# A change to a kernel

A Trainium2 kernel in Tile. Each change is traced through the code before it is run; then its result is given, and at the end why.

## The reference

~~~python
import numpy as np
import jax
import jax.numpy as jnp
def _softmax(x, axis=-1):
    return jax.nn.softmax(x, axis=axis)
def _gelu(x):
    return jax.nn.gelu(x, approximate=True)
def _silu(x):
    return jax.nn.silu(x)
def _sigmoid(x):
    return jax.nn.sigmoid(x)
def _layernorm(x, axis=-1, eps=1e-05):
    m = jnp.mean(x, axis=axis, keepdims=True)
    v = jnp.var(x, axis=axis, keepdims=True)
    return (x - m) / jnp.sqrt(v + eps)
def _scatter_add(tgt, idx, src, axis=0):
    return tgt.at[idx].add(src)
def _segment_sum(src, seg, n):
    return jax.ops.segment_sum(src, seg, n)
kernel_name = 'mk_prb_d1_jaxref_r4_046dae'
def setup_inputs(seed: int=0):
    np.random.seed(seed)
    _w = jnp.asarray
    def _L0_attn_setup():
        import jax, jax.numpy as jnp
        import numpy as np
        D_MODEL = 1024
        N_HEADS = 32
        HEAD_DIM = D_MODEL // N_HEADS
        CLIP_QKV = 8.0
        ALIBI_BIAS_MAX = 8.0
        LN_EPS = 1e-05
        def _alibi_slopes(n_heads: int, bias_max: float) -> jnp.ndarray:
            next_pow2 = 2 ** int(np.ceil(np.log2(n_heads)))
            m = np.arange(1, next_pow2 + 1, dtype=np.float32) * (bias_max / next_pow2)
            slopes = 1.0 / np.power(2.0, m)
            if next_pow2 != n_heads:
                slopes = np.concatenate([slopes[1::2], slopes[::2]])[:n_heads]
            return jnp.asarray(slopes)
        def _layer_norm(x, w, b):
            mu = jnp.mean(x, axis=-1, keepdims=True)
            var = jnp.mean(jnp.square(x - mu), axis=-1, keepdims=True)
            return (x - mu) * jax.lax.rsqrt(var + LN_EPS) * w + b
        key = jax.random.key(seed)
        ks = jax.random.split(key, 3)
        B, S = (1, 512)
        hidden_states = jax.random.normal(ks[0], (B, S, D_MODEL), dtype=jnp.float32)
        Wqkv = jax.random.normal(ks[1], (3 * D_MODEL, D_MODEL), dtype=jnp.float32) * 0.02
        Wout = jax.random.normal(ks[2], (D_MODEL, D_MODEL), dtype=jnp.float32) * 0.02
        return {'hidden_states': hidden_states, 'Wqkv': Wqkv, 'q_ln_w': jnp.ones((D_MODEL,), jnp.float32), 'q_ln_b': jnp.zeros((D_MODEL,), jnp.float32), 'k_ln_w': jnp.ones((D_MODEL,), jnp.float32), 'k_ln_b': jnp.zeros((D_MODEL,), jnp.float32), 'Wout': Wout}
    _L0_attn_in = _L0_attn_setup()
    def _L0_ffn_setup():
        import jax, jax.numpy as jnp
        import numpy as np
        def binarize_weight(W):
            alpha = jnp.mean(jnp.abs(W), axis=tuple(range(1, W.ndim)), keepdims=True)
            return alpha * jnp.sign(W)
        key = jax.random.key(seed)
        k1, k2, k3 = jax.random.split(key, 3)
        B, S, D_IN, D_OUT = (4, 512, 1024, 1024)
        x = jax.random.normal(k1, (B, S, D_IN), dtype=jnp.float32)
        weight_real = jax.random.normal(k2, (D_OUT, D_IN), dtype=jnp.float32)
        bias = jax.random.normal(k3, (D_OUT,), dtype=jnp.float32)
        return {'x': x, 'weight_real': weight_real, 'bias': bias}
    _L0_ffn_in = _L0_ffn_setup()
    _d = {'L0_attn_hidden_states': _L0_attn_in['hidden_states'], 'L0_attn_Wqkv': _L0_attn_in['Wqkv'], 'L0_attn_q_ln_w': _L0_attn_in['q_ln_w'], 'L0_attn_q_ln_b': _L0_attn_in['q_ln_b'], 'L0_attn_k_ln_w': _L0_attn_in['k_ln_w'], 'L0_attn_k_ln_b': _L0_attn_in['k_ln_b'], 'L0_attn_Wout': _L0_attn_in['Wout'], 'L0_ffn_weight_real': _L0_ffn_in['weight_real'], 'L0_ffn_bias': _L0_ffn_in['bias']}
    _x0 = _d['L0_attn_hidden_states']
    _d['L0_attn_hidden_states'] = jax.random.normal(jax.random.fold_in(jax.random.key(seed), 1), (2, 1024, 1024), dtype=_x0.dtype)
    del _x0
    return _d
def reference(L0_attn_hidden_states, L0_attn_Wqkv, L0_attn_q_ln_w, L0_attn_q_ln_b, L0_attn_k_ln_w, L0_attn_k_ln_b, L0_attn_Wout, L0_ffn_weight_real, L0_ffn_bias):
    def _L0_attn_ref(hidden_states, Wqkv, q_ln_w, q_ln_b, k_ln_w, k_ln_b, Wout):
        import jax, jax.numpy as jnp
        import numpy as np
        D_MODEL = 1024
        N_HEADS = 32
        HEAD_DIM = D_MODEL // N_HEADS
        CLIP_QKV = 8.0
        ALIBI_BIAS_MAX = 8.0
        LN_EPS = 1e-05
        def _alibi_slopes(n_heads: int, bias_max: float) -> jnp.ndarray:
            next_pow2 = 2 ** int(np.ceil(np.log2(n_heads)))
            m = np.arange(1, next_pow2 + 1, dtype=np.float32) * (bias_max / next_pow2)
            slopes = 1.0 / np.power(2.0, m)
            if next_pow2 != n_heads:
                slopes = np.concatenate([slopes[1::2], slopes[::2]])[:n_heads]
            return jnp.asarray(slopes)
        def _layer_norm(x, w, b):
            mu = jnp.mean(x, axis=-1, keepdims=True)
            var = jnp.mean(jnp.square(x - mu), axis=-1, keepdims=True)
            return (x - mu) * jax.lax.rsqrt(var + LN_EPS) * w + b
        B, S, _ = hidden_states.shape
        qkv = jnp.einsum('bsd,ed->bse', hidden_states, Wqkv)
        qkv = jnp.clip(qkv, -CLIP_QKV, CLIP_QKV)
        q, k, v = jnp.split(qkv, [D_MODEL, 2 * D_MODEL], axis=-1)
        q = _layer_norm(q, q_ln_w, q_ln_b)
        k = _layer_norm(k, k_ln_w, k_ln_b)
        q = q.reshape(B, S, N_HEADS, HEAD_DIM)
        k = k.reshape(B, S, N_HEADS, HEAD_DIM)
        v = v.reshape(B, S, N_HEADS, HEAD_DIM)
        scale = HEAD_DIM ** (-0.5)
        scores = jnp.einsum('bqhd,bkhd->bhqk', q, k) * scale
        slopes = _alibi_slopes(N_HEADS, ALIBI_BIAS_MAX)
        pos = jnp.arange(S)
        rel = (pos[None, :] - pos[:, None]).astype(jnp.float32)
        scores = scores + slopes[None, :, None, None] * rel[None, None]
        causal = pos[None, :] <= pos[:, None]
        scores = jnp.where(causal[None, None], scores, jnp.float32(-1e+30))
        probs = jax.nn.softmax(scores, axis=-1)
        out = jnp.einsum('bhqk,bkhd->bqhd', probs, v).reshape(B, S, D_MODEL)
        return jnp.einsum('bsd,ed->bse', out, Wout)
    def _L0_ffn_ref(x, weight_real, bias):
        import jax, jax.numpy as jnp
        import numpy as np
        def binarize_weight(W):
            alpha = jnp.mean(jnp.abs(W), axis=tuple(range(1, W.ndim)), keepdims=True)
            return alpha * jnp.sign(W)
        W = binarize_weight(weight_real)
        return jnp.einsum('bsi,oi->bso', x, W) + bias
    x = L0_attn_hidden_states
    xn = _layernorm(x, axis=-1)
    x = x + _L0_attn_ref(xn, L0_attn_Wqkv, L0_attn_q_ln_w, L0_attn_q_ln_b, L0_attn_k_ln_w, L0_attn_k_ln_b, L0_attn_Wout) + _L0_ffn_ref(xn, L0_ffn_weight_real, L0_ffn_bias)
    return x
_drawn_inputs = setup_inputs
def setup_inputs(seed=0):
    import zlib
    import numpy as np
    out = dict(_drawn_inputs(seed))
    spreads = {'L0_attn_q_ln_w': (1.0, 0.6),
     'L0_attn_q_ln_b': (0.0, 0.8),
     'L0_attn_k_ln_w': (1.0, 0.6),
     'L0_attn_k_ln_b': (0.0, 0.8)}
    factors = {'L0_attn_Wqkv': 8.0, 'L0_attn_Wout': 8.0}
    for name, (base, spread) in spreads.items():
        noise = np.random.default_rng([zlib.crc32(name.encode()), seed]).standard_normal(out[name].shape)
        drawn = base * np.exp(spread * noise) if base else spread * noise
        out[name] = jnp.asarray(drawn.astype(out[name].dtype))
    for name, factor in factors.items():
        out[name] = (out[name] * factor).astype(out[name].dtype)
    return out
~~~

## The kernel

This version passes the check below.

~~~python
from contextlib import ExitStack
import concourse.bass as bass
import concourse.tile as tile
from concourse import mybir
from concourse.masks import make_identity
from concourse._compat import with_exitstack
FP = mybir.dt.float32
AF = mybir.ActivationFunctionType
ALU = mybir.AluOpType
AX = mybir.AxisListType
N_HEADS = 32
HEAD_DIM = 32
CLIP_QKV = 8.0
ALIBI_BIAS_MAX = 8.0
EPS = 1e-5
MASKED = -3.0e38
@with_exitstack
def parallel_block_kernel(
    ctx: ExitStack,
    tc: tile.TileContext,
    x: bass.AP,
    wqkv_t: bass.AP,
    q_w: bass.AP,
    q_b: bass.AP,
    k_w: bass.AP,
    k_b: bass.AP,
    wout_t: bass.AP,
    wffn_t: bass.AP,
    bias: bass.AP,
    out: bass.AP,
):
    nc = tc.nc
    B, S, D = x.shape
    P = 128
    NT = S // P
    NC = D // P
    HALF = 512
    NH2 = D // HALF
    HG = HALF // HEAD_DIM
    DT = 3
    QK_SCALE = HEAD_DIM ** (-0.5)
    slopes = [2.0 ** (-(h + 1) * ALIBI_BIAS_MAX / N_HEADS) for h in range(N_HEADS)]
    const = ctx.enter_context(tc.tile_pool(name="const", bufs=1))
    kv = ctx.enter_context(tc.tile_pool(name="kv", bufs=1))
    wpool = ctx.enter_context(tc.tile_pool(name="w", bufs=9))
    tok = ctx.enter_context(tc.tile_pool(name="tok", bufs=NT))
    resid = ctx.enter_context(tc.tile_pool(name="resid", bufs=NT))
    work = ctx.enter_context(tc.tile_pool(name="work", bufs=6))
    small = ctx.enter_context(tc.tile_pool(name="small", bufs=4))
    ps_mm = ctx.enter_context(tc.tile_pool(name="ps_mm", bufs=2, space=bass.MemoryType.PSUM))
    ps_tr = ctx.enter_context(tc.tile_pool(name="ps_tr", bufs=2, space=bass.MemoryType.PSUM))
    ps_o = ctx.enter_context(tc.tile_pool(name="ps_o", bufs=2, space=bass.MemoryType.PSUM))
    ident = const.tile([P, P], FP, tag="ident", name="ident")
    make_identity(nc, ident)
    mean_w = const.tile([P, P], FP, tag="mean_w", name="mean_w")
    nc.vector.memset(mean_w, 1.0 / D)
    eps_t = const.tile([P, 1], FP, tag="eps", name="eps_t")
    nc.vector.memset(eps_t, EPS)
    rel = const.tile([P, S], FP, tag="rel", name="rel")
    nc.gpsimd.iota(
        rel,
        pattern=[[1, S]],
        base=-(S - P),
        channel_multiplier=-1,
        allow_small_or_imprecise_dtypes=True,
    )
    nc.gpsimd.affine_select(
        out=rel,
        in_=rel,
        compare_op=ALU.is_ge,
        fill=MASKED,
        base=S - P,
        pattern=[[-1, S]],
        channel_multiplier=1,
    )
    lnp = const.tile([P, 4, NC], FP, tag="lnp", name="lnp")
    for j, src in enumerate((q_w, q_b, k_w, k_b)):
        nc.sync.dma_start(lnp[:, j, :], src)
    lnq = const.tile([P, 2, NC], FP, tag="lnq", name="lnq")
    nc.vector.tensor_scalar(lnq, lnp[:, 0:2, :], QK_SCALE, None, ALU.mult)
    def load_weights(src, e0, what):
        tiles = []
        for c in range(NC):
            w = wpool.tile([P, D], FP, tag="w", name=f"w_{what}_{c}")
            nc.sync.dma_start(w, src[c * P : (c + 1) * P, e0 : e0 + D])
            tiles.append(w)
        return tiles
    def project(lhs, w, what):
        ps = ps_mm.tile([P, D], FP, tag="mm", name=f"mm_{what}")
        for c in range(NC):
            for n in range(NH2):
                nc.tensor.matmul(
                    ps[:, n * HALF : (n + 1) * HALF],
                    lhs[:, c, :],
                    w[c][:, n * HALF : (n + 1) * HALF],
                    start=(c == 0),
                    stop=(c == NC - 1),
                )
        return ps
    def normalize(dst, src, what):
        stats = small.tile([P, NH2, 6], FP, tag="stats", name=f"stats_{what}")
        for n in range(NH2):
            nc.vector.bn_stats(stats[:, n, :], src[:, n * HALF : (n + 1) * HALF])
        mv = small.tile([P, 2], FP, tag="mv", name=f"mv_{what}")
        nc.vector.bn_aggr(mv, stats.rearrange("p n s -> p (n s)"))
        rstd = small.tile([P, 1], FP, tag="rstd", name=f"rstd_{what}")
        nc.scalar.activation(rstd, mv[:, 1:2], AF.Sqrt, bias=eps_t)
        nc.vector.reciprocal(rstd, rstd)
        nc.vector.tensor_scalar(dst, src, mv[:, 0:1], rstd, ALU.subtract, ALU.mult)
    def to_channels(src, put, what):
        for g in range(NC // 4):
            ps = ps_tr.tile([P, 4, P], FP, tag="tr", name=f"tr_{what}_{g}")
            for j in range(4):
                c = g * 4 + j
                nc.tensor.transpose(ps[:, j, :], src[:, c * P : (c + 1) * P], ident)
            put(g * 4, ps)
    for b in range(B):
        w_f = load_weights(wffn_t, 0, f"f{b}")
        bias_bc = work.tile([P, D], FP, tag="oT", name=f"bias_{b}", bufs=1)
        nc.gpsimd.dma_start(bias_bc, bias.partition_broadcast(P))
        xres = [
            resid.tile([P, D], FP, tag="resid", name=f"x_{b}_{t}") for t in range(NT)
        ]
        for t in range(NT):
            nc.gpsimd.dma_start(xres[t], x[b, t * P : (t + 1) * P, :])
        alpha = ps_mm.tile([P, D], FP, tag="mm", name=f"alpha_{b}")
        for c in range(NC):
            aw = work.tile([P, D], FP, tag="raw", name=f"absw_{b}_{c}")
            nc.scalar.activation(aw, w_f[c], AF.Abs)
            for n in range(NH2):
                nc.tensor.matmul(
                    alpha[:, n * HALF : (n + 1) * HALF],
                    mean_w,
                    aw[:, n * HALF : (n + 1) * HALF],
                    start=(c == 0),
                    stop=(c == NC - 1),
                )
        for c in range(NC):
            nc.scalar.activation(w_f[c], w_f[c], AF.Sign)
            nc.vector.tensor_tensor(w_f[c], w_f[c], alpha, ALU.mult)
        xnT = []
        def norm_tile(t):
            xn = work.tile([P, D], FP, tag="raw", name=f"xn_{b}_{t}")
            normalize(xn, xres[t], f"x{b}_{t}")
            xt = tok.tile([P, NC, P], FP, tag="tok", name=f"xnT_{b}_{t}")
            def put(c0, ps):
                if c0 == 0:
                    nc.scalar.copy(xt[:, c0 : c0 + 4, :], ps)
                else:
                    nc.vector.tensor_copy(xt[:, c0 : c0 + 4, :], ps)
            to_channels(xn, put, f"x{b}_{t}")
            xnT.append(xt)
            nc.gpsimd.tensor_tensor(xres[t], xres[t], bias_bc, ALU.add)
        norm_tile(0)
        for t in range(NT):
            if t + 1 < NT:
                norm_tile(t + 1)
            ps = project(xnT[t], w_f, f"f{b}_{t}")
            nc.vector.tensor_tensor(xres[t], xres[t], ps, ALU.add)
        kT = kv.tile([P, NC, S], FP, tag="kT", name=f"kT_{b}")
        v = kv.tile([P, NT, D], FP, tag="v", name=f"v_{b}")
        qT = []
        def qk_tokens(t, w, what):
            ps = project(xnT[t], w, f"{what}{b}_{t}")
            raw = work.tile([P, D], FP, tag="raw", name=f"{what}raw_{b}_{t}")
            nc.vector.tensor_scalar(raw, ps, -CLIP_QKV, CLIP_QKV, ALU.max, ALU.min)
            normalize(raw, raw, f"{what}{b}_{t}")
            return raw
        def k_channels(t, raw):
            def put(c0, ps):
                for j in range(4):
                    c = c0 + j
                    dst = kT[:, c, t * P : (t + 1) * P]
                    sc, bi = lnp[:, 2, c : c + 1], lnp[:, 3, c : c + 1]
                    affine(dst, ps[:, j, :], sc, bi, c0)
            to_channels(raw, put, f"k{b}_{t}")
        def q_channels(t, raw):
            qt = tok.tile([P, NC, P], FP, tag="tok", name=f"qT_{b}_{t}")
            qT.append(qt)
            def put(c0, ps):
                for j in range(4):
                    c = c0 + j
                    sc, bi = lnq[:, 0, c : c + 1], lnq[:, 1, c : c + 1]
                    affine(qt[:, c, :], ps[:, j, :], sc, bi, c0)
            to_channels(raw, put, f"q{b}_{t}")
        def affine(dst, src, sc, bi, c0):
            if c0 == 0:
                nc.scalar.activation(dst, src, AF.Identity, bias=bi, scale=sc)
            else:
                nc.vector.tensor_scalar(dst, src, sc, bi, ALU.mult, ALU.add)
        w_k = load_weights(wqkv_t, D, f"k{b}")
        w_v = load_weights(wqkv_t, 2 * D, f"v{b}")
        w_q = load_weights(wqkv_t, 0, f"q{b}")
        w_o = load_weights(wout_t, 0, f"o{b}")
        pending = None
        for t in range(NT):
            raw = qk_tokens(t, w_k, "k")
            if pending is not None:
                k_channels(*pending)
            pending = (t, raw)
        for t in range(NT):
            ps = project(xnT[t], w_v, f"v{b}_{t}")
            nc.vector.tensor_scalar(
                v[:, t, :], ps, -CLIP_QKV, CLIP_QKV, ALU.max, ALU.min
            )
            if pending is not None:
                k_channels(*pending)
                pending = None
        for t in range(NT):
            raw = qk_tokens(t, w_q, "q")
            if pending is not None:
                q_channels(*pending)
            pending = (t, raw)
        q_channels(*pending)
        state = {}
        def scores(i, h):
            c, r0 = h // 4, HEAD_DIM * (h % 4)
            L = (i + 1) * P
            ps = ps_mm.tile([P, S], FP, tag="mm", name=f"sc_{b}_{i}_{h}")
            for k0 in range(0, L, HALF):
                k1 = min(k0 + HALF, L)
                nc.tensor.matmul(
                    ps[:, k0:k1],
                    qT[i][r0 : r0 + HEAD_DIM, c, :],
                    kT[r0 : r0 + HEAD_DIM, c, k0:k1],
                    start=True,
                    stop=True,
                )
            pr = work.tile([P, S], FP, tag="raw", name=f"pr_{b}_{i}_{h}")
            nc.vector.scalar_tensor_tensor(
                pr[:, :L], rel[:, S - L :], slopes[h], ps[:, :L], ALU.mult, ALU.add
            )
            nmax = small.tile([P, 1], FP, tag="nmax", name=f"nmax_{b}_{i}_{h}")
            nc.vector.tensor_reduce(nmax, pr[:, :L], AX.X, ALU.max, negate=True)
            den = small.tile([P, 1], FP, tag="den", name=f"den_{b}_{i}_{h}")
            nc.scalar.activation(pr[:, :L], pr[:, :L], AF.Exp, bias=nmax, accum_out=den)
            state["pr", i, h] = pr, den
        def normalize_probs(i, h):
            pr, den = state["pr", i, h]
            L = (i + 1) * P
            rden = small.tile([P, 1], FP, tag="rden", name=f"rden_{b}_{i}_{h}")
            nc.vector.reciprocal(rden, den)
            nc.vector.tensor_scalar(pr[:, :L], pr[:, :L], rden, None, ALU.mult)
        def transpose_probs(i, h):
            pr, _ = state.pop(("pr", i, h))
            parts = []
            for g0 in range(0, i + 1, 4):
                n = min(4, i + 1 - g0)
                ps = ps_tr.tile([P, 4, P], FP, tag="tr", name=f"trp_{b}_{i}_{h}_{g0}")
                for j in range(n):
                    kc = g0 + j
                    nc.tensor.transpose(
                        ps[:, j, :], pr[:, kc * P : (kc + 1) * P], ident
                    )
                pT = work.tile([P, 4, P], FP, tag="pT", name=f"pT_{b}_{i}_{h}_{g0}", bufs=4)
                nc.scalar.copy(pT[:, :n, :], ps[:, :n, :])
                parts.append(pT)
            state["pT", i, h] = parts
        def weigh_values(i, h):
            hg, hh = h // HG, h % HG
            r0 = HEAD_DIM * (h % 4)
            parts = state.pop(("pT", i, h))
            if hh == 0:
                state["o", i, hg] = ps_o.tile(
                    [P, NC // NH2, P], FP, tag="o", name=f"o_{b}_{i}_{hg}"
                )
            po = state["o", i, hg]
            for kc in range(i + 1):
                nc.tensor.matmul(
                    po[r0 : r0 + HEAD_DIM, hh // 4, :],
                    v[:, kc, h * HEAD_DIM : (h + 1) * HEAD_DIM],
                    parts[kc // 4][:, kc % 4, :],
                    start=(kc == 0),
                    stop=(kc == i),
                )
            if hh == HG - 1:
                if hg == 0:
                    state["oT", i] = work.tile(
                        [P, NC, P], FP, tag="oT", name=f"oT_{b}_{i}", bufs=1
                    )
                g0 = hg * (NC // NH2)
                nc.vector.tensor_copy(
                    state["oT", i][:, g0 : g0 + NC // NH2, :],
                    state.pop(("o", i, hg)),
                )
        def finish(i, h):
            if h == N_HEADS - 1:
                ps = project(state.pop(("oT", i)), w_o, f"o{b}_{i}")
                nc.vector.tensor_tensor(xres[i], xres[i], ps, ALU.add)
                nc.gpsimd.dma_start(out[b, i * P : (i + 1) * P, :], xres[i])
        items = [(i, h) for i in range(NT) for h in range(N_HEADS)]
        stages = (
            (0, scores),
            (1, normalize_probs),
            (DT, transpose_probs),
            (DT + 1, weigh_values),
            (DT + 2, finish),
        )
        for n in range(len(items) + stages[-1][0]):
            for behind, stage in stages:
                if 0 <= n - behind < len(items):
                    stage(*items[n - behind])
_OUT = ((2, 1024, 1024), "float32")
def kernel(**inputs):
    import numpy as _np
    import concourse.bacc as _bacc
    import concourse.tile as _tile
    from concourse import mybir as _mybir
    from concourse.bass_utils import run_bass_kernel_spmd as _run
    def given(name):
        return _np.asarray(inputs[name])
    def columns(name):
        return _np.ascontiguousarray(given(name).reshape(-1, 128).T)
    def transposed(name):
        return _np.ascontiguousarray(given(name).T)
    laid = {
        "x": _np.ascontiguousarray(given("L0_attn_hidden_states")),
        "wqkv_t": transposed("L0_attn_Wqkv"),
        "q_w": columns("L0_attn_q_ln_w"),
        "q_b": columns("L0_attn_q_ln_b"),
        "k_w": columns("L0_attn_k_ln_w"),
        "k_b": columns("L0_attn_k_ln_b"),
        "wout_t": transposed("L0_attn_Wout"),
        "wffn_t": transposed("L0_ffn_weight_real"),
        "bias": _np.ascontiguousarray(given("L0_ffn_bias")),
    }
    nc = _bacc.Bacc("TRN2", target_bir_lowering=False, num_devices=1)
    arrays, args = {}, []
    for name, a in laid.items():
        arrays[f"in_{name}_dram"] = a
        args.append(
            nc.dram_tensor(
                f"in_{name}_dram", a.shape, _mybir.dt.from_np(a.dtype), kind="ExternalInput"
            ).ap()
        )
    shape, dtype = _OUT
    args.append(
        nc.dram_tensor(
            "out_dram", shape, _mybir.dt.from_np(_np.dtype(dtype)), kind="ExternalOutput"
        ).ap()
    )
    with _tile.TileContext(nc) as tc:
        parallel_block_kernel(tc, *args)
    r = _run(nc, [arrays], core_ids=[0])
    return r.results[0]["out_dram"]
~~~

## The check

Each version is built for the chip and then run in the instruction-level simulator with its race detector on. The run must end, and the outputs must be finite and agree with the reference within bounds. A version can fail by a data race, a semaphore race, a deadlock, NaN or inf, wrong values, a read of memory that it has not written, or a refusal by the build. The simulator fills memory that was never written with NaN and refuses most reads of bytes that still belong to an earlier tile. Tile gives a tile its slot at its first write; tiles of one tag take their slots in the order in which the code first writes them, while other ready work may be reordered; a deadlock over slots is found when the kernel is built.

## Change 1, to the kernel above

~~~diff
--- before.py
+++ after.py
@@ -5,6 +5,7 @@
 from concourse.masks import make_identity
 from concourse._compat import with_exitstack
 FP = mybir.dt.float32
+BF = mybir.dt.bfloat16
 AF = mybir.ActivationFunctionType
 ALU = mybir.AluOpType
 AX = mybir.AxisListType
@@ -14,6 +15,7 @@
 ALIBI_BIAS_MAX = 8.0
 EPS = 1e-5
 MASKED = -3.0e38
+LOWEST = -3.4e38
 @with_exitstack
 def parallel_block_kernel(
     ctx: ExitStack,
@@ -36,22 +38,26 @@
     NC = D // P
     HALF = 512
     NH2 = D // HALF
-    HG = HALF // HEAD_DIM
-    DT = 3
+    G = 4
+    NQB = S // HALF
+    LEAD = 3
     QK_SCALE = HEAD_DIM ** (-0.5)
     slopes = [2.0 ** (-(h + 1) * ALIBI_BIAS_MAX / N_HEADS) for h in range(N_HEADS)]
+    ctx.enter_context(tc.manual_schedule())
     const = ctx.enter_context(tc.tile_pool(name="const", bufs=1))
     kv = ctx.enter_context(tc.tile_pool(name="kv", bufs=1))
     wpool = ctx.enter_context(tc.tile_pool(name="w", bufs=9))
-    tok = ctx.enter_context(tc.tile_pool(name="tok", bufs=NT))
-    resid = ctx.enter_context(tc.tile_pool(name="resid", bufs=NT))
     work = ctx.enter_context(tc.tile_pool(name="work", bufs=6))
     small = ctx.enter_context(tc.tile_pool(name="small", bufs=4))
-    ps_mm = ctx.enter_context(tc.tile_pool(name="ps_mm", bufs=2, space=bass.MemoryType.PSUM))
-    ps_tr = ctx.enter_context(tc.tile_pool(name="ps_tr", bufs=2, space=bass.MemoryType.PSUM))
+    dram = ctx.enter_context(tc.tile_pool(name="dram", bufs=2, space=bass.MemoryType.DRAM))
+    ps_s = ctx.enter_context(tc.tile_pool(name="ps_s", bufs=6, space=bass.MemoryType.PSUM))
     ps_o = ctx.enter_context(tc.tile_pool(name="ps_o", bufs=2, space=bass.MemoryType.PSUM))
     ident = const.tile([P, P], FP, tag="ident", name="ident")
     make_identity(nc, ident)
+    ident_b = const.tile([P, P], BF, tag="ident_b", name="ident_b")
+    nc.vector.tensor_copy(ident_b, ident)
+    ones_b = const.tile([P, P], BF, tag="ones_b", name="ones_b")
+    nc.vector.memset(ones_b, 1.0)
     mean_w = const.tile([P, P], FP, tag="mean_w", name="mean_w")
     nc.vector.memset(mean_w, 1.0 / D)
     eps_t = const.tile([P, 1], FP, tag="eps", name="eps_t")
@@ -73,11 +79,44 @@
         pattern=[[-1, S]],
         channel_multiplier=1,
     )
+    pos = const.tile([P, G, NT], FP, tag="pos", name="pos")
+    nc.gpsimd.iota(
+        pos,
+        pattern=[[0, G * NQB], [P, NT // NQB]],
+        base=-(HALF // 2),
+        channel_multiplier=1,
+        allow_small_or_imprecise_dtypes=True,
+    )
+    NO = NT
+    off = const.tile([P, NO], FP, tag="off", name="off")
+    nc.gpsimd.iota(
+        off,
+        pattern=[[P, NO]],
+        base=-(NT - NT // NQB) * P - HALF // 2,
+        channel_multiplier=1,
+        allow_small_or_imprecise_dtypes=True,
+    )
+    kpos = const.tile([P, N_HEADS, NO], FP, tag="kpos", name="kpos")
+    steep = const.tile([P, N_HEADS, NT], FP, tag="steep", name="steep")
+    inv_q = const.tile([P, NC], FP, tag="inv_q", name="inv_q")
+    for h in range(N_HEADS):
+        nc.gpsimd.tensor_scalar(kpos[:, h, :], off, slopes[h], None, ALU.mult)
+        nc.vector.memset(steep[:, h, :], 1.0 / slopes[h])
+        r0 = HEAD_DIM * (h % G)
+        nc.vector.memset(
+            inv_q[r0 : r0 + HEAD_DIM, h // G : h // G + 1], QK_SCALE / slopes[h]
+        )
     lnp = const.tile([P, 4, NC], FP, tag="lnp", name="lnp")
     for j, src in enumerate((q_w, q_b, k_w, k_b)):
         nc.sync.dma_start(lnp[:, j, :], src)
     lnq = const.tile([P, 2, NC], FP, tag="lnq", name="lnq")
-    nc.vector.tensor_scalar(lnq, lnp[:, 0:2, :], QK_SCALE, None, ALU.mult)
+    for j in range(2):
+        nc.vector.tensor_tensor(lnq[:, j, :], lnp[:, j, :], inv_q, ALU.mult)
+    shift_b = [
+        const.tile([P, NT, P], BF, tag=f"shift{n}", name=f"shift_b{n}") for n in range(2)
+    ]
+    for n in range(2):
+        nc.gpsimd.memset(shift_b[n], 0.0)
     def load_weights(src, e0, what):
         tiles = []
         for c in range(NC):
@@ -85,18 +124,18 @@
             nc.sync.dma_start(w, src[c * P : (c + 1) * P, e0 : e0 + D])
             tiles.append(w)
         return tiles
-    def project(lhs, w, what):
-        ps = ps_mm.tile([P, D], FP, tag="mm", name=f"mm_{what}")
-        for c in range(NC):
-            for n in range(NH2):
-                nc.tensor.matmul(
-                    ps[:, n * HALF : (n + 1) * HALF],
-                    lhs[:, c, :],
+    def project(lhs, t, w, what, put):
+        for n in range(NH2):
+            ps = ps_s.tile([P, HALF], FP, tag="s", name=f"mm_{what}_{n}")
+            for c in range(NC):
+                nc.tensor.matmul(
+                    ps,
+                    lhs[:, c, t * P : (t + 1) * P],
                     w[c][:, n * HALF : (n + 1) * HALF],
                     start=(c == 0),
                     stop=(c == NC - 1),
                 )
-        return ps
+            put(n, ps)
     def normalize(dst, src, what):
         stats = small.tile([P, NH2, 6], FP, tag="stats", name=f"stats_{what}")
         for n in range(NH2):
@@ -109,85 +148,90 @@
         nc.vector.tensor_scalar(dst, src, mv[:, 0:1], rstd, ALU.subtract, ALU.mult)
     def to_channels(src, put, what):
         for g in range(NC // 4):
-            ps = ps_tr.tile([P, 4, P], FP, tag="tr", name=f"tr_{what}_{g}")
+            ps = ps_o.tile([P, 4, P], FP, tag="o", name=f"tr_{what}_{g}")
             for j in range(4):
                 c = g * 4 + j
                 nc.tensor.transpose(ps[:, j, :], src[:, c * P : (c + 1) * P], ident)
             put(g * 4, ps)
     for b in range(B):
         w_f = load_weights(wffn_t, 0, f"f{b}")
-        bias_bc = work.tile([P, D], FP, tag="oT", name=f"bias_{b}", bufs=1)
+        bias_bc = work.tile([P, D], FP, tag="bias_bc", name=f"bias_{b}", bufs=1)
         nc.gpsimd.dma_start(bias_bc, bias.partition_broadcast(P))
-        xres = [
-            resid.tile([P, D], FP, tag="resid", name=f"x_{b}_{t}") for t in range(NT)
+        part = dram.tile([S, D], FP, tag="part", name=f"part_{b}")
+        alpha = [
+            ps_s.tile([P, HALF], FP, tag="s", name=f"alpha_{b}_{n}") for n in range(NH2)
         ]
-        for t in range(NT):
-            nc.gpsimd.dma_start(xres[t], x[b, t * P : (t + 1) * P, :])
-        alpha = ps_mm.tile([P, D], FP, tag="mm", name=f"alpha_{b}")
         for c in range(NC):
             aw = work.tile([P, D], FP, tag="raw", name=f"absw_{b}_{c}")
             nc.scalar.activation(aw, w_f[c], AF.Abs)
             for n in range(NH2):
                 nc.tensor.matmul(
-                    alpha[:, n * HALF : (n + 1) * HALF],
+                    alpha[n],
                     mean_w,
                     aw[:, n * HALF : (n + 1) * HALF],
                     start=(c == 0),
                     stop=(c == NC - 1),
                 )
-        for c in range(NC):
-            nc.scalar.activation(w_f[c], w_f[c], AF.Sign)
-            nc.vector.tensor_tensor(w_f[c], w_f[c], alpha, ALU.mult)
-        xnT = []
+        xq = kv.tile([P, NC, S], FP, tag="xq", name=f"xq_{b}")
+        xres = {}
+        def load_x(t):
+            xres[t] = work.tile([P, D], FP, tag="xres", name=f"x_{b}_{t}", bufs=3)
+            nc.gpsimd.dma_start(xres[t], x[b, t * P : (t + 1) * P, :])
         def norm_tile(t):
             xn = work.tile([P, D], FP, tag="raw", name=f"xn_{b}_{t}")
             normalize(xn, xres[t], f"x{b}_{t}")
-            xt = tok.tile([P, NC, P], FP, tag="tok", name=f"xnT_{b}_{t}")
             def put(c0, ps):
+                dst = xq[:, c0 : c0 + 4, t * P : (t + 1) * P]
                 if c0 == 0:
-                    nc.scalar.copy(xt[:, c0 : c0 + 4, :], ps)
+                    nc.scalar.copy(dst, ps)
                 else:
-                    nc.vector.tensor_copy(xt[:, c0 : c0 + 4, :], ps)
+                    nc.vector.tensor_copy(dst, ps)
             to_channels(xn, put, f"x{b}_{t}")
-            xnT.append(xt)
             nc.gpsimd.tensor_tensor(xres[t], xres[t], bias_bc, ALU.add)
+        load_x(0)
+        load_x(1)
         norm_tile(0)
+        for c in range(NC):
+            nc.scalar.activation(w_f[c], w_f[c], AF.Sign)
+            for n in range(NH2):
+                half = w_f[c][:, n * HALF : (n + 1) * HALF]
+                nc.vector.tensor_tensor(half, half, alpha[n], ALU.mult)
         for t in range(NT):
             if t + 1 < NT:
                 norm_tile(t + 1)
-            ps = project(xnT[t], w_f, f"f{b}_{t}")
-            nc.vector.tensor_tensor(xres[t], xres[t], ps, ALU.add)
+            def put_f(n, ps):
+                half = xres[t][:, n * HALF : (n + 1) * HALF]
+                nc.vector.tensor_tensor(half, half, ps, ALU.add)
+            project(xq, t, w_f, f"f{b}_{t}", put_f)
+            nc.gpsimd.dma_start(part[t * P : (t + 1) * P, :], xres[t])
+            if t + 2 < NT:
+                load_x(t + 2)
         kT = kv.tile([P, NC, S], FP, tag="kT", name=f"kT_{b}")
         v = kv.tile([P, NT, D], FP, tag="v", name=f"v_{b}")
-        qT = []
-        def qk_tokens(t, w, what):
-            ps = project(xnT[t], w, f"{what}{b}_{t}")
-            raw = work.tile([P, D], FP, tag="raw", name=f"{what}raw_{b}_{t}")
-            nc.vector.tensor_scalar(raw, ps, -CLIP_QKV, CLIP_QKV, ALU.max, ALU.min)
-            normalize(raw, raw, f"{what}{b}_{t}")
-            return raw
-        def k_channels(t, raw):
-            def put(c0, ps):
-                for j in range(4):
-                    c = c0 + j
-                    dst = kT[:, c, t * P : (t + 1) * P]
-                    sc, bi = lnp[:, 2, c : c + 1], lnp[:, 3, c : c + 1]
-                    affine(dst, ps[:, j, :], sc, bi, c0)
-            to_channels(raw, put, f"k{b}_{t}")
-        def q_channels(t, raw):
-            qt = tok.tile([P, NC, P], FP, tag="tok", name=f"qT_{b}_{t}")
-            qT.append(qt)
-            def put(c0, ps):
-                for j in range(4):
-                    c = c0 + j
-                    sc, bi = lnq[:, 0, c : c + 1], lnq[:, 1, c : c + 1]
-                    affine(qt[:, c, :], ps[:, j, :], sc, bi, c0)
-            to_channels(raw, put, f"q{b}_{t}")
         def affine(dst, src, sc, bi, c0):
             if c0 == 0:
                 nc.scalar.activation(dst, src, AF.Identity, bias=bi, scale=sc)
             else:
                 nc.vector.tensor_scalar(dst, src, sc, bi, ALU.mult, ALU.add)
+        def qk_tokens(t, w, what):
+            raw = work.tile([P, D], FP, tag="raw", name=f"{what}raw_{b}_{t}")
+            def put(n, ps):
+                half = raw[:, n * HALF : (n + 1) * HALF]
+                nc.vector.tensor_scalar(half, ps, -CLIP_QKV, CLIP_QKV, ALU.max, ALU.min)
+            project(xq, t, w, f"{what}{b}_{t}", put)
+            normalize(raw, raw, f"{what}{b}_{t}")
+            return raw
+        def channels(dst, par, at, t, raw, what):
+            def put(c0, ps):
+                for j in range(4):
+                    c = c0 + j
+                    sc, bi = par[:, at, c : c + 1], par[:, at + 1, c : c + 1]
+                    affine(dst[:, c, t * P : (t + 1) * P], ps[:, j, :], sc, bi, c0)
+            to_channels(raw, put, f"{what}{b}_{t}")
+        def k_channels(t, raw):
+            channels(kT, lnp, 2, t, raw, "k")
+        def q_channels(t, raw):
+            channels(xq, lnq, 0, t, raw, "q")
         w_k = load_weights(wqkv_t, D, f"k{b}")
         w_v = load_weights(wqkv_t, 2 * D, f"v{b}")
         w_q = load_weights(wqkv_t, 0, f"q{b}")
@@ -199,10 +243,10 @@
                 k_channels(*pending)
             pending = (t, raw)
         for t in range(NT):
-            ps = project(xnT[t], w_v, f"v{b}_{t}")
-            nc.vector.tensor_scalar(
-                v[:, t, :], ps, -CLIP_QKV, CLIP_QKV, ALU.max, ALU.min
-            )
+            def put_v(n, ps):
+                half = v[:, t, n * HALF : (n + 1) * HALF]
+                nc.vector.tensor_scalar(half, ps, -CLIP_QKV, CLIP_QKV, ALU.max, ALU.min)
+            project(xq, t, w_v, f"v{b}_{t}", put_v)
             if pending is not None:
                 k_channels(*pending)
                 pending = None
@@ -212,94 +256,180 @@
                 q_channels(*pending)
             pending = (t, raw)
         q_channels(*pending)
-        state = {}
-        def scores(i, h):
-            c, r0 = h // 4, HEAD_DIM * (h % 4)
+        st = {}
+        def open_group(g):
+            st["mx", g] = small.tile([P, G, NT], FP, tag="mx", name=f"mx_{b}_{g}", bufs=2)
+            st["nm", g] = small.tile([P, G, NT], FP, tag="nm", name=f"nm_{b}_{g}", bufs=2)
+            st["den", g] = small.tile([P, G, NT], FP, tag="den", name=f"den_{b}_{g}", bufs=2)
+        def first_scores(g, i, k0):
             L = (i + 1) * P
-            ps = ps_mm.tile([P, S], FP, tag="mm", name=f"sc_{b}_{i}_{h}")
-            for k0 in range(0, L, HALF):
-                k1 = min(k0 + HALF, L)
-                nc.tensor.matmul(
-                    ps[:, k0:k1],
-                    qT[i][r0 : r0 + HEAD_DIM, c, :],
-                    kT[r0 : r0 + HEAD_DIM, c, k0:k1],
+            n = min(HALF, L - k0)
+            for j in range(G):
+                r = slice(32 * j, 32 * j + 32)
+                ps = ps_s.tile([P, HALF], FP, tag="s", name=f"s1_{b}_{g}_{i}_{k0}_{j}")
+                nc.tensor.matmul(
+                    ps[:, :n],
+                    xq[r, g, i * P : (i + 1) * P],
+                    kT[r, g, k0 : k0 + n],
                     start=True,
                     stop=True,
                 )
-            pr = work.tile([P, S], FP, tag="raw", name=f"pr_{b}_{i}_{h}")
-            nc.vector.scalar_tensor_tensor(
-                pr[:, :L], rel[:, S - L :], slopes[h], ps[:, :L], ALU.mult, ALU.add
+                if k0 == 0:
+                    st["pr", g, i, j] = work.tile(
+                        [P, S], FP, tag="raw", name=f"pr_{b}_{g}_{i}_{j}"
+                    )
+                pr = st["pr", g, i, j]
+                o0 = S - L + k0
+                m = st["mx", g][:, j, i : i + 1]
+                nc.vector.tensor_tensor_reduce(
+                    out=pr[:, k0 : k0 + n],
+                    in0=ps[:, :n],
+                    in1=rel[:, o0 : o0 + n],
+                    scale=slopes[g * G + j],
+                    scalar=LOWEST if k0 == 0 else m,
+                    op0=ALU.add,
+                    op1=ALU.max,
+                    accum_out=m,
+                )
+            if k0 + n < L:
+                return
+            nm = st["nm", g]
+            nc.vector.tensor_scalar(
+                nm[:, :, i], st["mx", g][:, :, i], -1.0, None, ALU.mult
             )
-            nmax = small.tile([P, 1], FP, tag="nmax", name=f"nmax_{b}_{i}_{h}")
-            nc.vector.tensor_reduce(nmax, pr[:, :L], AX.X, ALU.max, negate=True)
-            den = small.tile([P, 1], FP, tag="den", name=f"den_{b}_{i}_{h}")
-            nc.scalar.activation(pr[:, :L], pr[:, :L], AF.Exp, bias=nmax, accum_out=den)
-            state["pr", i, h] = pr, den
-        def normalize_probs(i, h):
-            pr, den = state["pr", i, h]
-            L = (i + 1) * P
-            rden = small.tile([P, 1], FP, tag="rden", name=f"rden_{b}_{i}_{h}")
-            nc.vector.reciprocal(rden, den)
-            nc.vector.tensor_scalar(pr[:, :L], pr[:, :L], rden, None, ALU.mult)
-        def transpose_probs(i, h):
-            pr, _ = state.pop(("pr", i, h))
-            parts = []
-            for g0 in range(0, i + 1, 4):
-                n = min(4, i + 1 - g0)
-                ps = ps_tr.tile([P, 4, P], FP, tag="tr", name=f"trp_{b}_{i}_{h}_{g0}")
-                for j in range(n):
-                    kc = g0 + j
-                    nc.tensor.transpose(
-                        ps[:, j, :], pr[:, kc * P : (kc + 1) * P], ident
+            for j in range(G):
+                pr = st.pop(("pr", g, i, j))
+                nc.scalar.activation(
+                    pr[:, :L],
+                    pr[:, :L],
+                    AF.Exp,
+                    bias=nm[:, j, i : i + 1],
+                    accum_out=st["den", g][:, j, i : i + 1],
+                )
+        def shifts(g):
+            nm, den = st.pop(("nm", g)), st.pop(("den", g))
+            st.pop(("mx", g))
+            nc.scalar.activation(den, den, AF.Ln)
+            sh = small.tile([P, G, NT], FP, tag="sh", name=f"sh_{b}_{g}", bufs=2)
+            nc.vector.tensor_tensor(sh, nm, den, ALU.subtract)
+            nc.vector.tensor_tensor(sh, sh, steep[:, g * G : (g + 1) * G, :], ALU.mult)
+            nc.vector.tensor_tensor(sh, sh, pos, ALU.subtract)
+            sb = shift_b[g % 2].rearrange("p i (j r) -> p j i r", j=G)
+            for n in range(3):
+                nc.vector.tensor_copy(sb[:, :, :, n], sh)
+                if n < 2:
+                    nc.vector.tensor_tensor(sh, sh, sb[:, :, :, n], ALU.subtract)
+            ps = ps_o.tile([P, NT, P], BF, tag="o", name=f"trs_{b}_{g}")
+            for i in range(NT):
+                nc.tensor.transpose(ps[:, i, :], shift_b[g % 2][:, i, :], ident_b)
+            rows = small.tile([P, S], BF, tag="rows", name=f"rows_{b}_{g}", bufs=2)
+            nc.vector.tensor_copy(rows, ps.rearrange("p i q -> p (i q)"))
+            st["rows", g] = rows
+        def second_scores(g, qb, kt):
+            q0 = max(kt * P, qb * HALF)
+            n = (qb + 1) * HALF - q0
+            banks = [
+                ps_s.tile([P, HALF], FP, tag="s", name=f"s2_{b}_{g}_{qb}_{kt}_{j}")
+                for j in range(G)
+            ]
+            for j in range(G):
+                r = slice(32 * j, 32 * j + 32)
+                nc.tensor.matmul(
+                    banks[j][:, :n],
+                    kT[r, g, kt * P : (kt + 1) * P],
+                    xq[r, g, q0 : q0 + n],
+                    start=True,
+                    stop=False,
+                )
+            for j in range(G):
+                r = slice(32 * j, 32 * j + 3)
+                nc.tensor.matmul(
+                    banks[j][:, :n],
+                    ones_b[r, :],
+                    st["rows", g][r, q0 : q0 + n],
+                    start=False,
+                    stop=True,
+                )
+            a = kt - qb * (HALF // P) + NT - NT // NQB
+            for j in range(G):
+                h = g * G + j
+                pT = work.tile(
+                    [P, HALF], FP, tag="pT", name=f"pT_{b}_{g}_{qb}_{kt}_{j}", bufs=8
+                )
+                nc.scalar.activation(
+                    pT[:, :n],
+                    banks[j][:, :n],
+                    AF.Exp,
+                    bias=kpos[:, h, a : a + 1],
+                    scale=slopes[h],
+                )
+                if q0 == kt * P:
+                    nc.gpsimd.affine_select(
+                        out=pT[:, :P],
+                        in_=pT[:, :P],
+                        compare_op=ALU.is_ge,
+                        fill=0.0,
+                        base=0,
+                        pattern=[[1, P]],
+                        channel_multiplier=-1,
                     )
-                pT = work.tile([P, 4, P], FP, tag="pT", name=f"pT_{b}_{i}_{h}_{g0}", bufs=4)
-                nc.scalar.copy(pT[:, :n, :], ps[:, :n, :])
-                parts.append(pT)
-            state["pT", i, h] = parts
-        def weigh_values(i, h):
-            hg, hh = h // HG, h % HG
-            r0 = HEAD_DIM * (h % 4)
-            parts = state.pop(("pT", i, h))
-            if hh == 0:
-                state["o", i, hg] = ps_o.tile(
-                    [P, NC // NH2, P], FP, tag="o", name=f"o_{b}_{i}_{hg}"
-                )
-            po = state["o", i, hg]
-            for kc in range(i + 1):
-                nc.tensor.matmul(
-                    po[r0 : r0 + HEAD_DIM, hh // 4, :],
-                    v[:, kc, h * HEAD_DIM : (h + 1) * HEAD_DIM],
-                    parts[kc // 4][:, kc % 4, :],
-                    start=(kc == 0),
-                    stop=(kc == i),
-                )
-            if hh == HG - 1:
-                if hg == 0:
-                    state["oT", i] = work.tile(
-                        [P, NC, P], FP, tag="oT", name=f"oT_{b}_{i}", bufs=1
-                    )
-                g0 = hg * (NC // NH2)
+                st["pT", g, qb, kt, j] = pT
+        def weigh_values(g, qb, kt):
+            q0 = max(kt * P, qb * HALF)
+            n = (qb + 1) * HALF - q0
+            last = (qb + 1) * (HALF // P) - 1
+            if kt == 0:
+                st["o", g, qb] = ps_o.tile([P, HALF], FP, tag="o", name=f"o_{b}_{g}_{qb}")
+            po = st["o", g, qb]
+            for j in range(G):
+                h = g * G + j
+                nc.tensor.matmul(
+                    po[32 * j : 32 * j + 32, HALF - n :],
+                    v[:, kt, h * HEAD_DIM : (h + 1) * HEAD_DIM],
+                    st.pop(("pT", g, qb, kt, j))[:, :n],
+                    start=(kt == 0),
+                    stop=(kt == last),
+                )
+            if kt == last:
                 nc.vector.tensor_copy(
-                    state["oT", i][:, g0 : g0 + NC // NH2, :],
-                    state.pop(("o", i, hg)),
-                )
-        def finish(i, h):
-            if h == N_HEADS - 1:
-                ps = project(state.pop(("oT", i)), w_o, f"o{b}_{i}")
-                nc.vector.tensor_tensor(xres[i], xres[i], ps, ALU.add)
-                nc.gpsimd.dma_start(out[b, i * P : (i + 1) * P, :], xres[i])
-        items = [(i, h) for i in range(NT) for h in range(N_HEADS)]
-        stages = (
-            (0, scores),
-            (1, normalize_probs),
-            (DT, transpose_probs),
-            (DT + 1, weigh_values),
-            (DT + 2, finish),
-        )
-        for n in range(len(items) + stages[-1][0]):
-            for behind, stage in stages:
-                if 0 <= n - behind < len(items):
-                    stage(*items[n - behind])
+                    xq[:, g, qb * HALF : (qb + 1) * HALF], st.pop(("o", g, qb))
+                )
+        first, second = [], []
+        for g in range(NC):
+            for i in range(NT):
+                for k0 in range(0, (i + 1) * P, HALF):
+                    first.append((g, i, k0))
+            for qb in range(NQB):
+                for kt in range((qb + 1) * (HALF // P)):
+                    second.append((g, qb, kt))
+        per = len(first) // NC
+        lead = per + LEAD
+        for n in range(len(first) + lead + 1):
+            if n < len(first):
+                if n % per == 0:
+                    open_group(n // per)
+                first_scores(*first[n])
+                if n % per == per - 1:
+                    shifts(n // per)
+            m = n - lead
+            if 0 <= m < len(second):
+                second_scores(*second[m])
+            if 0 <= m - 1 < len(second):
+                weigh_values(*second[m - 1])
+        xr = {}
+        def load_part(t):
+            xr[t] = work.tile([P, D], FP, tag="xres", name=f"xr_{b}_{t}", bufs=3)
+            nc.gpsimd.dma_start(xr[t], part[t * P : (t + 1) * P, :])
+        load_part(0)
+        load_part(1)
+        for t in range(NT):
+            def put_o(n, ps):
+                half = xr[t][:, n * HALF : (n + 1) * HALF]
+                nc.vector.tensor_tensor(half, half, ps, ALU.add)
+            project(xq, t, w_o, f"o{b}_{t}", put_o)
+            nc.gpsimd.dma_start(out[b, t * P : (t + 1) * P, :], xr[t])
+            if t + 2 < NT:
+                load_part(t + 2)
 _OUT = ((2, 1024, 1024), "float32")
 def kernel(**inputs):
     import numpy as _np
~~~

### Trace

1. The hunks, in order.
 - Constants: `BF`, `LOWEST = -3.4e38`; `G = 4`, `NQB = 2`, `LEAD = 3`; `tc.manual_schedule()`.
 - New constants: `ident_b`, `ones_b`, `pos`, `off`, `kpos`, `steep`, `inv_q`, `shift_b`; `lnq` is now scaled by `inv_q`.
 - `project` works by 512-column halves through a `put`; `to_channels` uses tag "o".
 - Per batch: `part` in DRAM, `alpha` as two banks, `xq` for all tokens, `xres` with 3 slots.
 - Attention: two score passes, the second with keys on partitions; `pT` has 8 slots; `rows` is bf16; the mask comes after Exp.
 - Output: `part` is reloaded under tag "xres", the projection is added and the result stored.

2. Space, in bytes per partition, small tiles padded to 32.
 - const: 512+256+256+512+32+4096+128+32+1024+1024+32+128+64+4096 = 12192.
 - kv: three of 32768 = 98304. w: 9×4096 = 36864.
 - work: bias 4096 + raw 24576 + xres 12288 + pT 16384 = 57344.
 - small: stats 256, mv 128, rstd 128, mx/nm/den/sh 1024, rows 4096 = 5632.
 - The sum is 210336. The Trainium skill's SBUF page gives about 208 KiB usable, so about 2500 remain.
 - PSUM: 6+2 = 8 banks; `trs` is 8×128×2 = 2048 bytes, one bank. Both fit.

3. Are the position constants consistent? `pos[p,j,i]` is p + 128·(i mod 4) − 256, because `[[0, 8], [128, 4]]` runs over j·8+i. `off[p,a]` is p + 128a − 512 − 256. With `a = kt - qb * (HALF // P) + NT - NT // NQB` = kt − 4qb + 4, `off` is p + 128(kt − 4qb) − 256. The difference is key minus query. a runs 4..7 for qb=0 and 0..7 for qb=1, inside `NO` = 8.

4. First pass. `xq` holds q·QK_SCALE/slope, so (ps + rel)·slope is score plus ALiBi, reading `tensor_tensor_reduce` as `scale` applied after `op0`. Only in0 is in PSUM. At i=0, k0=0, n=128; at i=7, k0=0 and 512, n=512. The first trip starts from `LOWEST`, a finite fp32; the second starts from `m`, which the first wrote. Masked entries are near −3e38·slope, finite, and Exp gives 0. Each row has its diagonal key, so `den` is about 1 or more and Ln is finite.

5. `shifts`. `sh` is (−max − ln den)/slope − pos. Three bf16 pieces go to columns 32j+n of `shift_b`; the other columns were zeroed by `nc.gpsimd.memset(shift_b[n], 0.0)`. Transposing puts piece n of head j on partition 32j+n, and `r = slice(32 * j, 32 * j + 3)` reads exactly those. About 24 bits survive, enough for values of some thousands. The bf16 transposes use the bf16 identity and a bf16 output.

6. PSUM groups. `second_scores` opens four banks with `start=True`, then adds the K=3 product to each with `start=False`; row tiles j lie in different banks, so the row-tile collision is not met. `weigh_values` writes quadrant 32j of one bank; kt=0 has n=512 in both query blocks, so every column gets its start there, and later trips write `HALF - n :`. The PSUM page makes the cleared region bank × quadrant, so heads do not clear each other.

7. Slots and order. `per` = 4+8 = 12, as many as second items per group (4+8), so `lead` = 15. Group g ends its first pass and `shifts` at n=12g+11; its second pass starts at 12g+15. The last n is 111, giving m−1 = 95, the last item.
 - `pT`: second(m) needs four slots beside m−1's four; m−2's were read by an earlier `weigh_values`. Eight suffice.
 - `ps_s`: 4+4 exceeds six, but each bank's reader is written before the reuse that needs it.
 - `ps_o`: one open `po` plus `trs`; `trs` of g+1 comes at n=12g+23, while po(g,1) is open and po(g,0) is copied. No cycle.
 - `raw`: four of item i and two of i+1; the Exps of i precede. `rows` of g+2 comes at n=12g+35, after the last use at 12g+26.
 - `xres`: `load_x(3)` waits for the store of tile 0, issued earlier on the same queue. The w loads are the per-batch traffic on sync. No cycle.

8. Does reuse of `xq` lose data? `q_channels(t)` follows the q projection of t, and K and V were already projected. `xq[:, g, qb block]` is overwritten after kt=last of that block; group g's first pass is over, and block qb=1 reads other columns. All g are written before the output projection. `part` is written before `load_part`, through a pool tile that Tile tracks. Closed.

9. What does Exp see on the diagonal tile? The mask follows it: `nc.scalar.activation(pT[:, :n], ..., AF.Exp, bias=kpos..., scale=slopes[h])`, then `affine_select ... fill=0.0`. Before the select, keys later than the query are present, with exponent score + slope·(key − query) − max − ln den. Head 0 has slope 2^-0.25 = 0.841. For query 0 of the first tile, max is its own diagonal score and ln den is 0. Key 127 adds 0.841·127 = 106.8, plus a score difference with a spread of a few units. The fp32 limit for exp is about 88.7. Keys above roughly 106 overflow in row 0, and other heads near h=0 do likewise; every diagonal tile has such rows where ln den is small. The old kernel added `rel` with −3e38 before Exp, so nothing positive reached it.

10. Does the overflow survive? `affine_select` keeps query ≥ key and replaces the rest by 0.0, so the inf entries do not reach `weigh_values` if it is a true select; the outputs stay finite. Yet inf is written into `pT` and read by GpSimd. The listed failures count inf "on the way". Whether the run stops at such a write is not in the printed lines.

11. Correction to step 9's scope: entries with key ≤ query have exponents at or below about 0, so only discarded entries overflow.

12. Weighing. Space, slots, banks, indices and algebra close. One thing stays open: Exp of unmasked future keys for the steep heads gives inf in `pT` on every schedule, removed only afterwards by the select. If intermediate values must be finite, the run stops there at the first diagonal second-pass tile of group 0; otherwise it passes. The forecast is inf on the way, narrowly above a pass.

Verdict before the run: it produces NaN or inf (chance of passing: 46 in 100).

### Result

The version produced NaN or inf.

~~~text
NonfiniteError: dt.float32@s2_0_0_0_0_0_1980_set:[[512, 128], [1, 512]]_acted has 208 nonfinite elements, 0.3173828125%
~~~

## Trying a fix

Steps 9 and 12 found it: the message's `s2_0_0_0_0_0` is the first diagonal bank, `_acted` likely its Exp, and its 208 nonfinite elements are 0.317% of 128 × 512. The mask must enter before Exp, and GpSimd cannot reach PSUM, so VectorE adds it.

~~~diff
--- before.py
+++ after.py
@@ -107,4 +107,15 @@
             inv_q[r0 : r0 + HEAD_DIM, h // G : h // G + 1], QK_SCALE / slopes[h]
         )
+    future = const.tile([P, P], FP, tag="future", name="future")
+    nc.gpsimd.memset(future, 0.0)
+    nc.gpsimd.affine_select(
+        out=future,
+        in_=future,
+        compare_op=ALU.is_ge,
+        fill=MASKED,
+        base=0,
+        pattern=[[1, P]],
+        channel_multiplier=-1,
+    )
     lnp = const.tile([P, 4, NC], FP, tag="lnp", name="lnp")
     for j, src in enumerate((q_w, q_b, k_w, k_b)):
@@ -354,4 +365,8 @@
             for j in range(G):
                 h = g * G + j
+                if q0 == kt * P:
+                    nc.vector.tensor_tensor(
+                        banks[j][:, :P], banks[j][:, :P], future, ALU.add
+                    )
                 pT = work.tile(
                     [P, HALF], FP, tag="pT", name=f"pT_{b}_{g}_{qb}_{kt}_{j}", bufs=8
@@ -364,14 +379,4 @@
                     scale=slopes[h],
                 )
-                if q0 == kt * P:
-                    nc.gpsimd.affine_select(
-                        out=pT[:, :P],
-                        in_=pT[:, :P],
-                        compare_op=ALU.is_ge,
-                        fill=0.0,
-                        base=0,
-                        pattern=[[1, P]],
-                        channel_multiplier=-1,
-                    )
                 st["pT", g, qb, kt, j] = pT
         def weigh_values(g, qb, kt):
~~~

Future keys reach Exp as about -3e38 times the slope, finite even at slope 1/256, and become 0; kept entries gain 0.0. Only diagonal trips mask, and they need only their first 128 columns. `future` takes 512 of the about 2500 bytes that step 2 leaves. VectorE has one PSUM input and one SBUF input, and Tile orders it between the matmul and Exp. The untested later stages, the weighing and `part` above all, could still hide a second fault; a pass is likely. Chance of passing: 83 in 100.

The patched version passed the check.

The run bears out the cause and ends with outputs within bounds, so the later stages hid no second fault that this check finds; the patched version was not run on a chip. The patch cures the fault: future keys no longer reach Exp unmasked. It gives up the change's late select on GpSimd, and VectorE now stands between the matmuls and Exp on diagonal trips. The try's "must enter before Exp" is too strict: an upper bound on the exponent before Exp, with the late select kept, should also keep inf out of `pT`; that was not run. The other Exp, in `first_scores`, is already masked through `rel`.

## Why change 1 failed

The check's text lists NaN or inf among the failures, and the message shows that a tile inside the kernel counts, not only the outputs. Before the change `rel` put the mask into the scores ahead of both the max and Exp, so the subtracted max bounded every exponent that was left.

On a chip the discarded inf would likely be replaced by 0.0 before `weigh_values`, so only the checker objects. This rests on `affine_select` replacing rather than multiplying, which was not run.

The trace in hindsight. Step 9 decided it. One statement is false: step 10 says that the listed failures count inf "on the way", but the printed check has no such words; it lists NaN or inf and asks for finite outputs. The result settles step 10's doubt, and step 12 named the right tile. Two claims of step 9 rest on a guess: "every diagonal tile has such rows", and "other heads near h=0 do likewise". Head 1 has 0.707·127 = 89.8, barely over the limit, and head 2 has 75.5, so it would need a score difference above 13. The message shows head 0 only. The patched version's pass bears out the closed points of step 12 as far as this check reaches.

To carry over. When a causal mask moves from before Exp to after it, and the subtracted max covers only allowed keys, compute the largest exponent of a discarded entry, here slope times 127 plus the score difference, less ln den, against the fp32 limit.
